# A change to a kernel

A Trainium2 kernel in Tile. Each change is traced through the code before it is run; then its result is given, and at the end why.

## The inputs

From the reference program:

~~~python
kernel_name = 'mk_metaformer_d1_conv_nchw256_00edd8'
~~~

The reference program's inputs, by name, type and shape:

~~~text
x: float32 [4, 256, 32, 32]
L0_conv_norm_w: float32 [256]
L0_conv_norm_b: float32 [256]
L0_conv_skip_scale: float32 [1]
L0_conv_m_inw: float32 [4, 256, 64]
L0_conv_m_convw: float32 [4, 128, 4]
L0_conv_m_convb: float32 [4, 128]
L0_conv_m_xpw: float32 [4, 36, 128]
L0_conv_m_dtw: float32 [4, 128, 4]
L0_conv_m_dtb: float32 [4, 128]
L0_conv_m_alog: float32 [4, 128, 16]
L0_conv_m_d: float32 [4, 128]
L0_conv_m_outw: float32 [4, 64, 128]
L0_conv_qdw_w: float32 [4, 64, 3]
L0_conv_qdw_b: float32 [4]
L0_conv_qpw_w: float32 [4, 4, 1]
L0_conv_qpw_b: float32 [4]
L0_conv_rdw_w: float32 [256, 1, 3]
L0_conv_rdw_b: float32 [256]
L0_conv_rpw_w: float32 [256, 256, 1]
L0_conv_rpw_b: float32 [256]
L0_conv_fdw_w: float32 [512, 1, 3]
L0_conv_fdw_b: float32 [512]
L0_conv_fpw_w: float32 [256, 512, 1]
L0_conv_fpw_b: float32 [256]
L0_conv_lc_w: float32 [256, 1, 3]
L0_conv_lc_b: float32 [256]
L0_conv_attn_inw: float32 [768, 256]
L0_conv_attn_inb: float32 [768]
L0_conv_attn_outw: float32 [256, 256]
L0_conv_attn_outb: float32 [256]
L0_conv_lgn_w: float32 [256]
L0_conv_lgn_b: float32 [256]
L0_conv_fc_w: float32 [256, 512]
L0_conv_fc_b: float32 [256]
L0_conv_dwc_w: float32 [256, 1, 3, 3]
L0_conv_dwc_b: float32 [256]
L0_conv_proj_w: float32 [256, 256]
L0_conv_proj_b: float32 [256]
L0_ffn_Wg: float32 [256, 8]
L0_ffn_bg: float32 [8]
L0_ffn_W1: float32 [8, 256, 1024]
L0_ffn_b1: float32 [8, 1024]
L0_ffn_W2: float32 [8, 1024, 256]
L0_ffn_b2: float32 [8, 256]
~~~

## The kernel

This version passes the check below. Parts that the changes do not touch are left out, as marked.

~~~python
# ... lines 1 to 4 stand in the diff
from concourse.bass import ds, ts
from concourse.masks import make_identity
from concourse._compat import with_exitstack
F32 = mybir.dt.float32
AF = mybir.ActivationFunctionType
ALU = mybir.AluOpType
AX = mybir.AxisListType
P = 128
C = 256
NC2 = C // P
HH = WW = 32
N = HH * WW
HALF = 512
NB, DM, DIN, DS, DTR, KC = 4, 64, 128, 16, 4, 4
NHEAD, HD = 8, 32
NE, DFF = 8, 1024
NHC = DFF // P
_VECS = [
    ("norm_w", 2), ("norm_b", 2), ("lgn_w", 2), ("lgn_b", 2), ("fc_b", 2), ("dwc_b", 2),
    ("proj_b", 2), ("rdw_b", 2), ("rpw_b", 2), ("fdw_b", 4), ("fpw_b", 2), ("lc_b", 2),
    ("attn_outb", 2), ("qpw_b", 2), ("skip", 1), ("convb", NB), ("dtb", NB), ("dskip", NB),
    ("qk_b", 8), ("qdw_b", 1), ("convw", NB * KC), ("alog", NB * DS), ("rdw_w", 6),
    ("fdw_w", 12), ("lc_w", 6), ("dwc_w", 18), ("b1", NE * NHC),
]
_AT = {}
_ncol = 0
for _n, _k in _VECS:
    _AT[_n] = _ncol
    _ncol += _k
# ... lines 34 to 39 stand in the diff
    B = args[0].shape[0]
    fpool = ctx.enter_context(tc.tile_pool(name="flag", bufs=1))
    sums = fpool.tile([P, 2, B * 4], F32, name="sums")
    bad = fpool.tile([1, 1], mybir.dt.int32, name="bad")
    network(tc, *args, sums=sums, bad=bad)
    again = nc.values_load(
        bad[0:1, 0:1], min_val=0, max_val=1, skip_runtime_bounds_check_because="0 or 1"
    )
    with tc.If(again > 0):
        network(tc, *args)
@with_exitstack
def network(
    ctx: ExitStack,
    tc: tile.TileContext,
    x: bass.AP,
    vecs: bass.AP,
    inwT: bass.AP,
    xpwT: bass.AP,
    dtwT: bass.AP,
    moutT: bass.AP,
    qdwT: bass.AP,
    qpwT: bass.AP,
    rpwT: bass.AP,
    fpwT: bass.AP,
    wqkT: bass.AP,
    wvT: bass.AP,
    vbias: bass.AP,
    aoutT: bass.AP,
    fcT: bass.AP,
    projT: bass.AP,
    Wg: bass.AP,
    bg: bass.AP,
    W1: bass.AP,
    W2: bass.AP,
    b2: bass.AP,
    out: bass.AP,
# ... lines 76 to 82 stand in the diff
    psum = ctx.enter_context(tc.tile_pool(name="psum", bufs=8, space=bass.MemoryType.PSUM))
    def ps_tile(name):
        return psum.tile([P, HALF], F32, tag="ps", name=name)
    dram = ctx.enter_context(tc.tile_pool(name="x1_dram", bufs=1, space=bass.MemoryType.DRAM))
    XD = [dram.tile([P, NC2, N], F32, name=f"XD_{b}") for b in range(B)]
    XL = [dram.tile([P, NC2, N], F32, name=f"XL_{b}") for b in range(B)]
    V = cpool.tile([P, NCOL], F32, name="V")
    nc.scalar.dma_start(V, vecs)
    def col(name, i=0, rows=slice(0, P)):
# ... lines 92 to 98 stand in the diff
    nc.gpsimd.memset(eps6, 1e-6)
    eps5 = cpool.tile([P, 1], F32, name="eps5")
    nc.gpsimd.memset(eps5, 1e-5)
    eps11 = cpool.tile([P, 1], F32, name="eps11")
    nc.gpsimd.memset(eps11, 1e-11)
    one = cpool.tile([P, 1], F32, name="one")
    nc.gpsimd.memset(one, 1.0)
    experts = Experts(
# ... lines 107 to 112 stand in the diff
        name="act2", bufs=17
    ) as act2, tc.tile_pool(name="steps", bufs=2) as actd, tc.tile_pool(
        name="steps4", bufs=6
    ) as acts, tc.tile_pool(name="rows", bufs=3) as actc, tc.tile_pool(
        name="small", bufs=1
    ) as small, tc.tile_pool(
        name="spread", bufs=2, space=bass.MemoryType.DRAM
    ) as spread:
        def load(ap, name, eng):
            t = wp.tile(list(ap.shape), F32, name=name)
            eng.dma_start(t, ap)
            return t
        inwT_s = load(inwT, "inwT_s", nc.scalar)
        xpwT_s = load(xpwT, "xpwT_s", nc.scalar)
        moutT_s = load(moutT, "moutT_s", nc.scalar)
        qdwT_s = load(qdwT, "qdwT_s", nc.gpsimd)
        qpwT_s = load(qpwT, "qpwT_s", nc.gpsimd)
# ... lines 130 to 163 left out
        for co in range(NC2):
            for ci in range(NC2):
                nc.tensor.matmul(
                    prp[:, co : co + 1], projT_s[:, ci, ts(co, P)], col("norm_b", ci),
# ... lines 168 to 172 left out
        for ci in range(NC2):
            nc.vector.tensor_scalar(
                projT_s[:, ci, :], projT_s[:, ci, :], col("norm_w", ci), None, ALU.mult
# ... lines 176 to 184 left out
        for c in range(NC2):
            nc.tensor.matmul(
                fbp[:, 0:1], ones_mean, col("fc_b", c), start=(c == 0), stop=(c == NC2 - 1)
# ... lines 188 to 192 left out
        ones = experts.every
# ... lines 194 to 196 left out
        nc.vector.tensor_reduce(quads, ident.rearrange("p (s g) -> p g s", s=4), AX.X, ALU.add)
# ... lines 198 to 206 left out
        def weights():
            for n in range(NB):
# ... lines 209 to 211 left out
                nc.vector.tensor_tensor(
                    diag, ident.rearrange("p (a d) -> p a d", a=1).to_broadcast([P, KC, P]),
# ... lines 214 to 227 left out
            for n in range(NB):
                xp = ps(f"xpw_{n}")
                nc.tensor.transpose(xp[0:DTR, 0:P], xpwT_s[:, n, 0:DTR], ident)
                xpw = a2(f"xpw_s_{n}", DTR)
                nc.scalar.copy(xpw[:, 0:P], xp[0:DTR, 0:P])
# ... lines 233 to 235 left out
                nc.scalar.copy(wdt[:, n, :], wd[:, 0:P])
# ... lines 237 to 252 left out
            nc.gpsimd.memset(t[:, :, 0:1], 0.0)
            nc.gpsimd.memset(t[:, :, N + 1 : N + 2], 0.0)
            return t
        def a4(name):
            return act4.tile([P, N], F32, tag="a4", name=name)
        def a2(name, rows=P):
            return act2.tile([rows, HALF], F32, tag="a2", name=name)
        def half(h):
            return ts(h, HALF)
        def log_exp():
            nc.scalar.preload_act_table_set(LOG_EXP)
        def root(r, var, eps, scale=1.0):
            nc.scalar.activation(r, var, AF.Ln, bias=eps, scale=scale)
            nc.scalar.activation(r, r, AF.Exp, scale=-0.5)
        def product(name, w, co, chunks):
            out = ps(name)
            for ci, chunk in enumerate(chunks):
# ... lines 270 to 275 stand in the diff
            for ci, chunk in enumerate(chunks):
# ... lines 277 to 282 stand in the diff
            for at in range(len(items) + lag):
# ... lines 284 to 290 stand in the diff
            nc.scalar.activation(
                dst[:, c, :], src[:, c_src, 0:N], AF.Identity, bias=bias, scale=col(w, 3 * wi)
            )
            yield 1
            for k in (1, 2):
                nc.vector.scalar_tensor_tensor(
                    dst[:, c, :], src[:, c_src, k : k + N], col(w, 3 * wi + k), dst[:, c, :],
                    ALU.mult, ALU.add,
                )
                yield 1
        def depthwise3_pe(name, dst, src, w, at, bias):
            diags = []
            def diagonals(c):
                for k in range(3):
                    diags.append(small.tile([P, P], F32, tag="diag", name=f"dg_{name}_{c}_{k}", bufs=4))
                    nc.scalar.activation(
                        diags[-1], ident, AF.Copy, scale=col(w, 3 * (at + c) + k)
                    )
            def taps(item):
                c, h = item
                out = ps(f"{name}_{c}_{h}")
                for k in range(3):
                    nc.tensor.matmul(
                        out, diags[3 * c + k], src[:, c, ds(k + h * HALF, HALF)],
                        start=(k == 0), stop=(k == 2),
                    )
                if item == (0, 1):
                    diagonals(1)
                return out
            diagonals(0)
            yield 1
            yield from in_turn(
                CO_H, taps,
                lambda item, out: nc.scalar.activation(
                    dst[:, item[0], half(item[1])], out, AF.Identity, bias=col(bias, at + item[0])
                ),
            )
# ... lines 328 to 331 left out
        def normalised(b):
            xn = XN[b] = act8.tile([P, NC2, N + LEFT], F32, tag="a8", name=f"xn_{b}")
            nc.gpsimd.memset(xn[:, :, 0:LEFT], 0.0)
            def part(c, h):
                return xn[:, c, ds(LEFT + h * HALF, HALF)]
            nc.sync.dma_start(xn[:, :, LEFT:], x[b].rearrange("(c p) n -> p c n", p=P))
            yield 4
            def centre(h, mean):
                for c in range(NC2):
                    nc.vector.tensor_tensor(part(c, h), part(c, h), mean, ALU.subtract)
            yield from in_turn(
                range(2), lambda h: column_mean(f"mean_{b}_{h}", [part(c, h) for c in range(NC2)]),
                centre,
            )
            r1, r2 = a4(f"r1_{b}"), a4(f"r2_{b}")
            for h in range(2):
                sq = [a2(f"sq_{b}_{h}_{c}") for c in range(NC2)]
# ... lines 349 to 355 stand in the diff
                root(r2[:, half(h)], var, eps11, scale=1.0 + 1e-5)
                yield 1
            for c in range(NC2):
                xl = a4(f"xl_{b}_{c}")
                nc.gpsimd.tensor_tensor(xl, xn[:, c, LEFT:], r1, ALU.mult)
                yield 1
                nc.vector.tensor_tensor(xn[:, c, LEFT:], xn[:, c, LEFT:], r2, ALU.mult)
                yield 1
                nc.sync.dma_start(XL[b][:, c, :], xl)
                nc.gpsimd.tensor_scalar(
                    xn[:, c, LEFT:], xn[:, c, LEFT:], col("norm_w", c), col("norm_b", c),
                    ALU.mult, ALU.add,
                )
                yield 1
        T = {}
        LEAD = 3
        NSTEP = GS * GD
# ... lines 373 to 389 left out
        def copy_z(b, n, h):
            if h == 0:
                T[b, n, "z"] = a4(f"z_{b}_{n}")
            nc.scalar.copy(T[b, n, "z"][:, half(h)], T[b, n, h, "zp"])
        def silu(b, n):
            u = T[b, n, "u"] = a4(f"u_{b}_{n}")
            for h in range(2):
                nc.scalar.activation(
                    u[:, half(h)], T[b, n, h, "up"], AF.Silu, bias=col("convb", n)
# ... lines 399 to 407 left out
        def softplus(b, n, h):
            dtp = T[b, n, h, "dtp"]
            low = T[b, n, h, "low"] = a2(f"low_{b}_{n}_{h}")
            over = T[b, n, h, "over"] = a2(f"over_{b}_{n}_{h}")
            nc.scalar.activation(low, dtp, AF.Abs, bias=col("dtb", n))
            nc.scalar.activation(over, dtp, AF.Relu, bias=col("dtb", n))
            nc.scalar.activation(low, low, AF.Exp, scale=-1.0)
            nc.scalar.activation(low, low, AF.Ln, bias=one)
        def sum_dt(b, n, h):
            both = T[b, n, h, "dt"] = actd.tile([P, 2, HALF], F32, tag="dt", name=f"dt_{b}_{n}_{h}")
            nc.gpsimd.tensor_tensor(both[:, 0, :], T[b, n, h, "low"], T[b, n, h, "over"], ALU.add)
# ... lines 419 to 429 left out
        def project_c(b, n, h):
            cp = T[b, n, h, "cp"] = ps(f"cp_{b}_{n}_{h}")
            nc.tensor.matmul(
                cp[0:DS], xpwT_s[:, n, DTR + DS :], T[b, n, "u"][:, half(h)], start=True, stop=True
            )
        def copy_c(b, n, h):
            c_rows = a2(f"c_{b}_{n}_{h}", DS)
            nc.scalar.copy(c_rows, T[b, n, h, "cp"][0:DS])
            cd = T[b, n, h, "cd"] = spread.tile([DS, HALF], F32, tag="cd", name=f"cd_{b}_{n}_{h}")
            nc.sync.dma_start(cd, c_rows)
        def spread_c(b, n, h, q):
            t = T[b, n, h, "cs", q] = actc.tile([P, HALF], F32, tag="cs", name=f"cs_{b}_{n}_{h}_{q}")
            for i, r in enumerate(states):
                s = 4 * q + i
                nc.sync.dma_start(t[r], T[b, n, h, "cd"][s : s + 1, :].to_broadcast([32, HALF]))
        def spread_b(b, n, h, q):
            bs = T[b, n, h, "bs", q] = ps(f"bs_{b}_{n}_{h}_{q}")
            for i, r in enumerate(states):
                s = DTR + 4 * q + i
                nc.tensor.matmul(
                    bs[r], xpwT_s[:, n, s : s + 1].to_broadcast([P, 32]),
                    T[b, n, "u"][:, half(h)], start=True, stop=True,
                )
        def decay(b, n, h, i):
            q, g = divmod(i, GD)
            dA = T[b, n, h, "dA", i] = a2(f"dA_{b}_{n}_{h}_{i}")
            nc.scalar.activation(
                dA, T[b, n, h, "dts", g][:, 0, :], AF.Exp, scale=A[:, g, n, q : q + 1]
            )
        def step(b, n, h, i):
            q, g = divmod(i, GD)
            dBu = ps(f"dBu_{b}_{n}_{h}_{i}")
            nc.vector.tensor_tensor(
                dBu, T[b, n, h, "dts", g][:, 1, :], T[b, n, h, "bs", q], ALU.mult
            )
            hs = T[b, n, h, "hs", i] = a2(f"hs_{b}_{n}_{h}_{i}")
            if h == 0 and i == 0:
                T[b, n, "last"] = small.tile([P, NSTEP], F32, tag="last", name=f"last_{b}_{n}", bufs=2)
            last = T[b, n, "last"][:, i : i + 1]
            nc.vector.tensor_tensor_scan(
                hs, T[b, n, h, "dA", i], dBu, 0.0 if h == 0 else last, ALU.mult, ALU.add
            )
            if h == 0:
                nc.gpsimd.tensor_copy(last, hs[:, HALF - 1 : HALF])
            nc.gpsimd.tensor_tensor(hs, hs, T[b, n, h, "cs", q], ALU.mult)
        def sums_of(b, n, h, q):
            if q == 0:
                T[b, n, h, "yp"] = ps(f"yp_{b}_{n}_{h}")
            for g in range(GD):
                nc.tensor.matmul(
                    T[b, n, h, "yp"][ts(g, 32)], quads, T[b, n, h, "hs", q * GD + g],
                    start=(q == 0), stop=(q == GS - 1),
                )
        def gather(b, n, h):
            y = T[b, n, h, "y"] = a2(f"y_{b}_{n}_{h}")
            nc.vector.scalar_tensor_tensor(
                y, T[b, n, "u"][:, half(h)], col("dskip", n), T[b, n, h, "yp"], ALU.mult, ALU.add
            )
            nc.gpsimd.tensor_tensor(y, y, T[b, n, "z"][:, half(h)], ALU.mult)
        def project_out(b, n, h):
            _, rows = where(n)
            op = T[b, n, h, "op"] = ps(f"op_{b}_{n}_{h}")
            nc.tensor.matmul(op[rows], moutT_s[:, n, :], T[b, n, h, "y"], start=True, stop=True)
        def add_skip(b, n, h):
            c, rows = where(n)
            if n == 0 and h == 0:
                XM[b] = a8_padded(f"xm_{b}")
            nc.vector.scalar_tensor_tensor(
                XM[b][rows, c, ds(1 + h * HALF, HALF)], XN[b][rows, c, ds(LEFT + h * HALF, HALF)],
                col("skip", 0, rows), T[b, n, h, "op"][rows], ALU.mult, ALU.add,
            )
        before = {
            2: [(sums_of, GS - 1)], 4: [(gather,)], 6: [(project_out,)], 8: [(add_skip,)],
        }
# ... lines 504 to 516 left out
        def first_part():
# ... lines 518 to 520 left out
            for h in range(2):
                nc.scalar.activation(
                    u[:, half(h)], T[0, 0, h, "up"], AF.Silu, bias=col("convb", 0)
# ... lines 524 to 542 left out
        def scan(at, i, stop):
            b, n, h = parts[at]
            q, g = divmod(i, GD)
            if at > 0:
                for what, *args in before.get(i, ()):
                    if parts[at - 1] not in finished:
                        what(*parts[at - 1], *args)
            if at + 1 < len(parts):
                for what, *args in behind.get(i, ()):
                    if what is not spread_b or not stop:
                        what(*parts[at + 1], *args)
            nb, nn = (b, n + 1) if n + 1 < NB else (b + 1, 0)
            if nb < B:
                for what, *args in group[h].get(i, ()):
                    what(nb, nn, *args)
# ... lines 558 to 571 left out
            part = parts[at]
            finished.add(part)
            sums_of(*part, GS - 1)
            yield 1
            gather(*part)
            yield 2
            project_out(*part)
            yield 1
            add_skip(*part)
            yield 1
        def resume(at):
            spread_b(*parts[at], 0)
            for i in range(LEAD):
                decay(*parts[at], i)
        XM2 = {}
        def convolutions(b):
            xl = XM2[b] = a8_padded(f"xl_{b}")
# ... lines 589 to 595 stand in the diff
            qs, qd = [], []
            for h in range(2):
                qd.append(ps(f"qd_{b}_{h}"))
                for i in range(6):
                    c, k = divmod(i, 3)
                    nc.tensor.matmul(
                        qd[h][0:NB], qdwT_s[:, c, k, :], xm[:, c, ds(k + h * HALF, HALF)],
                        start=(i == 0), stop=(i == 5),
                    )
                    if i % 3 == 2:
                        yield 1
            for h in range(2):
                yield 1 - h
                qs.append(a2(f"qs_{b}_{h}", NB))
                nc.scalar.activation(
                    qs[h], qd[h][0:NB], AF.Identity, bias=col("qdw_b", 0, slice(0, NB))
                )
            yield 1
            def gate(c):
                gp = []
                for h in range(2):
                    gp.append(ps(f"gp_{b}_{c}_{h}"))
# ... lines 618 to 622 left out
            def sigmoid(c, gp):
                gs.append(a4(f"g_{b}_{c}"))
                for h in range(2):
                    nc.scalar.activation(
                        gs[c][:, half(h)], gp[h], AF.Sigmoid, bias=col("qpw_b", c)
                    )
                log_exp()
            yield from in_turn(range(NC2), gate, sigmoid)
# ... lines 631 to 635 left out
            yield from depthwise3_pe(f"rd_{b}", d[1], xm, "rdw_w", 0, "rdw_b")
            def residual(at, r):
                co, h = at
                inner = xm[:, co, ds(1 + h * HALF, HALF)]
                nc.vector.scalar_tensor_tensor(inner, r, col("rpw_b", co), inner, ALU.add, ALU.add)
            yield from in_turn(
# ... lines 642 to 647 left out
            yield from depthwise3_pe(f"fd1_{b}", d[1], xm, "fdw_w", NC2, "fdw_b")
            def mixed(at, r):
                co, h = at
                inner = xl[:, co, ds(1 + h * HALF, HALF)]
                nc.vector.scalar_tensor_tensor(inner, r, col("fpw_b", co), inner, ALU.add, ALU.add)
            yield from in_turn(
# ... lines 654 to 658 left out
            yield from prepared(b)
        def largest(b, g, q, k):
# ... lines 661 to 677 left out
            nc.tensor.transpose(tp[0 : 4 * N // P, 0:P], mneg.rearrange("p i a -> p (i a)"), ident)
            mT = small.tile([4 * N // P, P], F32, tag="mT", name=f"mT_{b}_{g}")
            nc.scalar.copy(mT, tp[0 : 4 * N // P, 0:P])
# ... lines 681 to 689 left out
        def prepared(b):
# ... lines 691 to 701 left out
            yield from in_turn(
                range(NK // 2), values,
                lambda t2, vp: nc.scalar.copy(
# ... lines 705 to 710 left out
            yield from in_turn(
# ... lines 712 to 714 left out
                    [xm2[:, ci, ds(1 + at[2] * HALF, HALF)] for ci in range(NC2)],
                ),
                lambda at, r: nc.scalar.activation(
                    qk[at[0]][:, at[1], half(at[2])], r, AF.Identity,
                    bias=qk_b[:, 2 * at[1] + at[0] : 2 * at[1] + at[0] + 1],
                ),
            )
        def attention(b):
            v8, qk = QKV.pop(b)
            rows = [
                largest(b, g, qk[g][:, 0, :], qk[g][:, 1, :]) if shifted else None
                for g in range(2)
            ]
            yield 1
            steps = [(g, h, kt) for g in range(2) for h in range(2) for kt in range(NK)]
            def logits(g, h, kt):
                q, k = qk[g][:, 0, :], qk[g][:, 1, :]
                sts = [ps(f"st_{b}_{g}_{h}_{kt}_{i}") for i in range(4)]
                for i in range(4):
                    r = ts(i, HD)
                    nc.tensor.matmul(
                        sts[i], k[r, ts(kt, P)], q[r, half(h)], start=True, stop=not shifted
                    )
                    if shifted:
                        nc.tensor.matmul(
                            sts[i], ones[HD * i : HD * i + 1, :],
                            rows[g][HD * i : HD * i + 1, half(h)], start=False, stop=True,
                        )
                es = [a2(f"e_{b}_{g}_{h}_{kt}_{i}") for i in range(4)]
                for i in range(4):
                    nc.scalar.activation(es[i], sts[i], AF.Exp, scale=1.0 / HD**0.5)
                return es
            ahead = logits(*steps[0])
            pairs, accs, ending = [], [None, None], []
            def sum_pair():
                kt, acc, es = pairs.pop()
                for i in range(4):
                    nc.tensor.matmul(
                        acc[ts(i, HD)], ones[:, 0:HD], es[i], start=(kt == 1), stop=(kt == NK - 1)
                    )
            def end_block(g, h, values, total):
                low, out = a2(f"low_{b}_{g}_{h}"), OT[b][g][:, half(h)]
                nc.vector.tensor_copy(low, total)
                nc.vector.tensor_copy(out, values)
                yield
                for q in range(2):
                    quarter = low[:, ts(q, HALF // 2)]
                    nc.vector.reciprocal(quarter, quarter)
                    yield
                nc.vector.tensor_tensor(out, out, low, ALU.mult)
                if not shifted:
                    at = (2 * b + g) * 2 + h
                    nc.vector.tensor_reduce(sums[:, 0, at : at + 1], low, AX.X, ALU.min)
                    yield
                    nc.vector.tensor_reduce(sums[:, 1, at : at + 1], low, AX.X, ALU.max)
            for at, (g, h, kt) in enumerate(steps):
                es = ahead
                if at + 1 < len(steps):
                    ahead = logits(*steps[at + 1])
                if kt == 0:
                    accs = [ps(f"av_{b}_{g}_{h}_{w}") for w in range(2)]
                for i in range(4):
                    nc.tensor.matmul(
                        accs[0][ts(i, HD)], v8[:, kt, ts(4 * g + i, HD)], es[i],
                        start=(kt == 0), stop=(kt == NK - 1),
                    )
                if pairs:
                    sum_pair()
                    if kt == 0:
                        next(ending[0])
                if kt % 2 == 0:
                    first = es
                else:
                    for i in range(4):
                        nc.vector.tensor_tensor(first[i], first[i], es[i], ALU.add)
                    pairs.append((kt, accs[1], first))
                    if ending and next(ending[0], ending) is ending:
                        ending.pop()
                if kt == NK - 1:
                    assert not ending
                    ending.append(end_block(g, h, *accs))
                if at == len(steps) - 3:
                    T["attended", b] = True
                yield 1
            sum_pair()
            for _ in ending.pop():
                yield 1
        def local(b):
            yield 3
            XLOC[b] = a8(f"xloc_{b}")
            for c in range(NC2):
                yield from depthwise3(XLOC[b], c, XM2[b], c, "lc_w", c, col("lc_b", c))
            del XM2[b]
        def mixing(b):
            xloc, oT = XLOC.pop(b), OT.pop(b)
            xglo = a8(f"xglo_{b}")
            yield from in_turn(
                CO_H, lambda at: product(
                    f"ao_{b}_{at[0]}_{at[1]}", aoutT_s, at[0],
                    [oT[ci][:, half(at[1])] for ci in range(NC2)],
                ),
                lambda at, r: nc.scalar.activation(
                    xglo[:, at[0], half(at[1])], r, AF.Identity, bias=ob[:, at[0] : at[0] + 1]
                ),
            )
            xc = a8(f"xc_{b}")
            both = (xloc, xglo)
            yield from in_turn(
                CO_H, lambda at: product(
                    f"fc_{b}_{at[0]}_{at[1]}", fcT_s, at[0],
                    [both[ci // 2][:, ci % 2, half(at[1])] for ci in range(4)],
                ),
                lambda at, r: nc.scalar.activation(
                    xc[:, at[0], half(at[1])], r, AF.Identity, bias=fcb[:, at[0] : at[0] + 1]
                ),
            )
            def inverse_deviation(name):
                r = a4(f"r_{name}")
                def squares(h):
                    sq = [a2(f"sq_{name}_{h}_{c}") for c in range(NC2)]
                    for c in range(NC2):
                        nc.scalar.activation(sq[c], xc[:, c, half(h)], AF.Square)
                    return sq
# ... lines 838 to 844 stand in the diff
                yield 1
                for c in range(NC2):
                    nc.vector.tensor_tensor(xc[:, c, :], xc[:, c, :], r, ALU.mult)
                    yield 1
            yield from inverse_deviation(f"lgn_{b}")
            for c in range(NC2):
                nc.scalar.activation(
                    xc[:, c, :], xc[:, c, :], AF.Gelu, bias=col("lgn_b", c), scale=col("lgn_w", c)
                )
            log_exp()
            yield 2
            mv = small.tile([P, NC2, 2], F32, tag="mv", name=f"mv_{b}")
            for c in range(NC2):
                st = small.tile([P, 2, 6], F32, tag="bn", name=f"bn_{b}_{c}", bufs=2)
                for h in range(2):
                    nc.vector.bn_stats(st[:, h, :], xc[:, c, half(h)])
                nc.vector.bn_aggr(mv[:, c, :], st.rearrange("p a b -> p (a b)"))
                yield 1
            rs = small.tile([P, NC2, 2], F32, tag="rs", name=f"rs_{b}")
            root(rs[:, :, 0:1], mv[:, :, 1:2], eps5)
            yield 1
            nc.vector.scalar_tensor_tensor(
                rs[:, :, 1:2], mv[:, :, 0:1], -1.0, rs[:, :, 0:1], ALU.mult, ALU.mult
            )
# ... lines 869 to 881 stand in the diff
                    nc.scalar.activation(
# ... lines 883 to 889 stand in the diff
                    move = at_i.start - to_i.start
                    for h in range(2):
                        lo, hi = max(to_i.start, h * HH // 2), min(to_i.stop, (h + 1) * HH // 2)
                        nc.tensor.matmul(
                            banks[c][h].rearrange("p (i j) -> p i j", j=WW)[
                                :, lo - h * HH // 2 : hi - h * HH // 2, to_j
                            ],
                            diags[c, k], xz[c][:, lo + move : hi + move, at_j],
                            start=(k == 4), stop=(k == 8),
                        )
            for c in range(NC2):
                xz.append(
                    act4.tile([P, HH, WW], F32, tag="a4", name=f"xz_{b}_{c}")
                )
                nc.scalar.activation(
                    xz[c].rearrange("p i j -> p (i j)"), xc[:, c, :], AF.Identity,
                    bias=rs[:, c, 1:2], scale=rs[:, c, 0:1],
# ... lines 907 to 918 stand in the diff
                        )
            yield 1
            xc = xi
            def centre(h, mean):
                for c in range(NC2):
                    nc.vector.tensor_tensor(
                        xc[:, c, half(h)], xc[:, c, half(h)], mean, ALU.subtract
                    )
            xr = a8(f"xr_{b}")
            nc.sync.dma_start(xr, x[b].rearrange("(c p) n -> p c n", p=P))
            yield from in_turn(
                range(2),
                lambda h: column_mean(f"mean_{b}_{h}", [xc[:, c, half(h)] for c in range(NC2)]),
                centre,
            )
            yield from inverse_deviation(f"fin_{b}")
            def residual(at, r):
# ... lines 936 to 938 left out
                    inner, r, prb[:, co : co + 1], inner, ALU.add, ALU.add
                )
            yield from in_turn(
                CO_H, lambda at: product(
                    f"pr_{b}_{at[0]}_{at[1]}", projT_s, at[0],
                    [xc[:, ci, half(at[1])] for ci in range(NC2)],
                ), residual,
            )
            nc.sync.dma_start(XD[b], xr)
            yield from experts.dispatch(
                b, xr, act8.tile(experts.XR, F32, tag="a8", name=f"XR_{b}"), root
            )
        ALL = {
            mybir.EngineType.PE, mybir.EngineType.DVE, mybir.EngineType.Activation,
            mybir.EngineType.Pool, mybir.EngineType.SP,
        }
        running = []
# ... lines 956 to 966 stand in the diff
                        running.remove(one_)
                        break
        def drain():
            while running:
                beat()
        def one_by_one(*what):
            for w in what:
                yield from w
        def whole(b):
            T["whole", b] = True
        PARTS = 2 * NB
        with tc.manual_schedule(engines=ALL):
            log_exp()
# ... lines 980 to 985 stand in the diff
                    stop = b > 0 and p == PARTS // 2 - 1 or at == len(parts) - 1
                    if b == 0 and p == 2:
                        start(normalised(1))
                    if b > 0 and p == 0:
                        start(convolutions(b - 1))
                    for i in range(NSTEP):
# ... lines 992 to 998 stand in the diff
                            one_by_one(attention(b - 1), mixing(b - 1)), finish_part(at),
                            local(b - 1),
                        )
                        if b + 1 < B:
                            start(normalised(b + 1))
                        while not T.get(("attended", b - 1)):
                            beat()
                        resume(at + 1)
            start(finish_part(len(parts) - 1))
            drain()
            whole(B - 1)
            start(convolutions(B - 1))
            drain()
            start(attention(B - 1), local(B - 1))
            drain()
            start(mixing(B - 1))
            drain()
    if not shifted:
        with tc.tile_pool(name="judge", bufs=1) as jp:
            most = jp.tile([P, 1], F32, name="most")
            nc.vector.tensor_reduce(most, sums[:, 1, :], AX.X, ALU.max)
            nc.vector.tensor_scalar(most, most, SPAN, None, ALU.is_ge)
            least = jp.tile([P, 1], F32, name="least")
            nc.vector.tensor_reduce(least, sums[:, 0, :], AX.X, ALU.min)
            nc.vector.tensor_scalar(least, least, 1.0 / SPAN, None, ALU.is_le)
            nc.vector.tensor_tensor(most, most, least, ALU.max)
            any_ = ps_tile("any")
            nc.tensor.matmul(any_[0:1, 0:1], ones_mean[:, 0:1], most, start=True, stop=True)
            nc.vector.tensor_scalar(bad, any_[0:1, 0:1], 0.0, None, ALU.is_gt)
    experts.run()
def queue_behind(tc, ins, other):
    tc.add_manual_dep(
        ins.ins, other.ins.name,
        mybir.DependencyInfo(mybir.DependencyClass.NoSync, mybir.DependencyReason.DATA),
        reason="order of one queue",
    )
class Experts:
    T = 256
# ... lines 1037 to 1039 left out
    def __init__(self, ctx, tc, psum, XD, b1, ident, eps5, ones_mean, Wg, bg, W1, W2, b2, out):
        nc = self.nc = tc.nc
        self.tc, self.psum, self.XD, self.b1, self.ident, self.eps5 = tc, psum, XD, b1, ident, eps5
        self.W1, self.W2, self.b2, self.out = W1, W2, b2, out
        B = self.B = len(XD)
        T, NT = self.T, self.NT
# ... lines 1046 to 1085 left out
        self.before = m0.tile([P, P], F32, name="before")
# ... lines 1087 to 1097 left out
    def blank_rows(self, at):
        ins = self.nc.scalar.dma_start(
# ... lines 1100 to 1103 left out
        for other in self.sent:
            self.tc.declare_no_dep(ins.ins, other.ins, reason="no two share a row")
        self.sent.append(ins)
    def blank_ends(self):
# ... lines 1108 to 1113 left out
        for e in range(NE):
            self.blank_rows(
                nc.values_load(
                    ends[0:1, e, :], engines=[mybir.EngineType.Activation], min_val=0,
                    max_val=self.SPARE - self.T,
                    skip_runtime_bounds_check_because="made from counts of at most NTOK rows",
# ... lines 1120 to 1128 left out
        at = self.s1(f"at{tagname}")
# ... lines 1130 to 1144 left out
    def dispatch(self, b, X1, XR, root):
# ... lines 1146 to 1150 left out
        for t2 in range(NT // 2):
            raw = bank(f"raw_{b}_{t2}")
            for t in range(2):
                for c in range(NC2):
                    nc.tensor.transpose(
                        raw[:, ds(t * C + c * P, P)], X1[:, c, ts(2 * t2 + t, P)], self.ident
                    )
            yield 1
            nc.scalar.copy(
# ... lines 1160 to 1162 left out
            for t in (2 * t2, 2 * t2 + 1):
                st = m0.tile([P, 6], F32, tag="st", name=f"st_{b}_{t}", bufs=3)
                nc.vector.bn_stats(st, XR[:, t, 0:C])
                nc.vector.bn_aggr(mv[:, t, :], st)
# ... lines 1167 to 1209 left out
        nc.vector.reciprocal(w_1, w_1)
# ... lines 1211 to 1251 left out
        for j in range(2):
            for t in range(NT):
                nc.gpsimd.memset(apart, 0.0)
                ins = nc.gpsimd.indirect_dma_start(
# ... lines 1256 to 1259 left out
                for other in self.sent:
                    tc.declare_no_dep(ins.ins, other.ins, reason="no two share a row")
                self.sent.append(ins)
                yield 2
    def follow(self, ins, others, reason):
# ... lines 1265 to 1267 left out
        for other in others:
            self.tc.add_manual_dep(ins.ins, other.ins.name, kind, reason=reason)
    def tables(self, m1):
        nc, B, T, NTILE, NTOK = self.nc, self.B, self.T, self.NTILE, self.NTOK
# ... lines 1272 to 1324 left out
    def one_tile(self, j, m2, wm):
        nc, tc, psum, T, ROW = self.nc, self.tc, self.psum, self.T, self.ROW
        why = "made from counts of at most NTOK rows"
# ... lines 1328 to 1338 left out
        ins = nc.sync.dma_start(xs, self.XS[ds(row, T), :].rearrange("(t p) c -> p t c", p=P))
        if j == 0:
            self.follow(ins, self.sent, "all rows are in")
            self.loaded = ins
        else:
            queue_behind(tc, ins, self.loaded)
# ... lines 1345 to 1356 left out
        for t in range(2):
            for c in range(NC2):
                nc.tensor.transpose(xp[:, ds(c * T + t * P, P)], xs[:, t, ts(c, P)], self.ident)
# ... lines 1360 to 1395 left out
        for t in range(2):
            nc.vector.tensor_scalar(ys[:, t, :], ys[:, t, :], wgt[:, t, :], None, ALU.mult)
            nc.gpsimd.indirect_dma_start(
# ... lines 1399 to 1402 left out
    def bring_back(self, b, m2):
# ... lines 1404 to 1407 left out
        for j in range(2):
# ... lines 1409 to 1412 left out
            yy.append(y)
        nc.gpsimd.tensor_tensor(yy[0], yy[0], yy[1], ALU.add)
        for c in range(NC2):
            for h in range(2):
                op = self.psum.tile([P, HALF], F32, tag="ps", name=f"o_{b}_{c}_{h}")
                for t in range(NT // 2):
                    nc.tensor.transpose(
                        op[:, ts(t, P)], yy[0][:, h * (NT // 2) + t, ts(c, P)], self.ident
# ... lines 1421 to 1424 left out
def _layout(inp):
    import numpy as np
    g = {k.replace("L0_conv_", "").replace("L0_ffn_", "ffn_"): np.asarray(v) for k, v in inp.items()}
    def T(w):
        return w.T.reshape(-1, P, w.shape[0]).transpose(1, 0, 2)
    def vec(v):
        return v.reshape(-1, P).T
    def taps(w):
        t = w.reshape(w.shape[0] // P, P, -1)
        return t.transpose(1, 0, 2).reshape(P, -1)
    qw, kw, vw = g["attn_inw"][:C], g["attn_inw"][C : 2 * C], g["attn_inw"][2 * C :]
# ... lines 1436 to 1438 left out
    for i, (w, bias) in enumerate(((qw, qb), (kw, kb))):
# ... lines 1440 to 1452 left out
    cols = {k: vec(g[k]) for k in (
        "norm_w", "norm_b", "lgn_w", "lgn_b", "fc_b", "dwc_b", "proj_b", "rdw_b", "rpw_b",
        "fdw_b", "fpw_b", "lc_b", "attn_outb")}
    cols.update(
# ... lines 1457 to 1460 left out
        rdw_w=taps(g["rdw_w"]), fdw_w=taps(g["fdw_w"]), lc_w=taps(g["lc_w"]),
# ... lines 1462 to 1464 left out
    return {
        "x": x.reshape(x.shape[0], C, N),
# ... lines 1467 to 1487 left out
def kernel(**inputs):
    import numpy as _np
    import concourse.bacc as _bacc
    import concourse.tile as _tile
    from concourse.bass_utils import run_bass_kernel_spmd as _run
    nc = _bacc.Bacc("TRN2", target_bir_lowering=False, num_devices=1)
    arrays, args = {}, []
    for name, a in _layout(inputs).items():
        a = _np.ascontiguousarray(a)
        arrays[f"in_{name}_dram"] = a
        args.append(
            nc.dram_tensor(
                f"in_{name}_dram", a.shape, mybir.dt.from_np(a.dtype), kind="ExternalInput"
            ).ap()
        )
    shape = inputs["x"].shape
    args.append(nc.dram_tensor("out_0_dram", (shape[0], C, N), F32, kind="ExternalOutput").ap())
    with _tile.TileContext(nc) as tc:
        kernel_body(tc, *args)
    r = _run(nc, [arrays], core_ids=[0])
    return r.results[0]["out_0_dram"].reshape(shape)
~~~

## The check

Each version is built for the chip and then run in the instruction-level simulator with its race detector on. The run must end, and the outputs must be finite and agree with the reference within bounds. A version can fail by a data race, a semaphore race, a deadlock, NaN or inf, wrong values, a read of memory that it has not written, or a refusal by the build. The simulator fills memory that was never written with NaN and refuses most reads of bytes that still belong to an earlier tile. Tile gives a tile its slot at its first write; tiles of one tag take their slots in the order in which the code first writes them, while other ready work may be reordered; a deadlock over slots is found when the kernel is built.

## Change 1, to the kernel above

~~~diff
--- before.py
+++ after.py
@@ -1,4 +1,5 @@
 from contextlib import ExitStack
+from inspect import isgenerator
 import concourse.bass as bass
 import concourse.tile as tile
 from concourse import mybir
@@ -34,6 +35,44 @@
 NCOL = _ncol
 SPAN = 1e18
 LOG_EXP = "natural_log_exp_and_others"
+class Meter:
+    def __init__(self, engine, cost):
+        self.engine, self.cost, self.us = engine, cost, 0.0
+    def __getattr__(self, name):
+        method = getattr(self.engine, name)
+        def call(*args, **kw):
+            self.us += self.cost(name, *args, **kw)
+            return method(*args, **kw)
+        return call
+def _columns(ap):
+    n = 1
+    for k in ap.shape[1:]:
+        n *= k
+    return n
+def _vector_us(name, *args, **kw):
+    ins = args[1] if name in ("tensor_reduce", "bn_stats") else kw.get("out", args[0] if args else 0)
+    rate = {"tensor_tensor_scan": 2.4e-3, "reciprocal": 6.5e-3}.get(name, 1.2e-3)
+    return 0.06 + rate * _columns(ins)
+def _scalar_us(name, *args, **kw):
+    return 0.15 + 1e-3 * _columns(args[0]) if name in ("activation", "copy") else 0.0
+def _gpsimd_us(name, *args, **kw):
+    if name == "indirect_dma_start":
+        return 1.0
+    return 0.1 + 2e-3 * _columns(args[0]) if name.startswith("tensor") else 0.1
+def _tensor_us(name, out, a, b, **kw):
+    if name == "transpose":
+        return 0.3
+    us = 1.67e-3 * _columns(b)
+    return us / 4 if 32 in (a.shape[0], out.shape[0]) else us
+class Metered:
+    def __init__(self, nc):
+        self.nc = nc
+        self.vector = Meter(nc.vector, _vector_us)
+        self.scalar = Meter(nc.scalar, _scalar_us)
+        self.gpsimd = Meter(nc.gpsimd, _gpsimd_us)
+        self.tensor = Meter(nc.tensor, _tensor_us)
+    def __getattr__(self, name):
+        return getattr(self.nc, name)
 @with_exitstack
 def kernel_body(ctx: ExitStack, tc: tile.TileContext, *args):
     nc = tc.nc
@@ -76,7 +115,7 @@
     sums=None,
     bad=None,
 ):
-    nc = tc.nc
+    nc = Metered(tc.nc)
     shifted = sums is None
     B = x.shape[0]
     cpool = ctx.enter_context(tc.tile_pool(name="consts", bufs=1))
@@ -92,7 +131,7 @@
         at = _AT[name] + i
         return V[rows, at : at + 1]
     ident = cpool.tile([P, P], F32, name="ident")
-    make_identity(nc, ident)
+    make_identity(tc.nc, ident)
     ones_mean = cpool.tile([P, P], F32, name="ones_mean")
     nc.gpsimd.memset(ones_mean, 1.0 / C)
     eps6 = cpool.tile([P, 1], F32, name="eps6")
@@ -107,6 +146,7 @@
         ctx, tc, psum, XD, V[:, _AT["b1"] : _AT["b1"] + NE * NHC], ident, eps5, ones_mean, Wg, bg,
         W1, W2, b2, out,
     )
+    experts.nc = nc
     with tc.tile_pool(name="w_conv", bufs=1) as wp, tc.tile_pool(
         name="act8", bufs=8
     ) as act8, tc.tile_pool(name="act4", bufs=7) as act4, tc.tile_pool(
@@ -270,6 +310,7 @@
                 nc.tensor.matmul(
                     out, w[:, ci, ts(co, P)], chunk, start=(ci == 0), stop=(ci == len(chunks) - 1)
                 )
+                yield 0
             return out
         def column_mean(name, chunks):
             out = ps(name)
@@ -277,6 +318,7 @@
                 nc.tensor.matmul(
                     out, ones_mean, chunk, start=(ci == 0), stop=(ci == len(chunks) - 1)
                 )
+                yield 0
             return out
         def in_turn(items, make, use, lag=2):
             made = []
@@ -284,7 +326,8 @@
                 if at >= lag:
                     use(items[at - lag], made[at - lag])
                 if at < len(items):
-                    made.append(make(items[at]))
+                    one_ = make(items[at])
+                    made.append((yield from one_) if isgenerator(one_) else one_)
                 yield 1
         CO_H = [(co, h) for co in range(NC2) for h in range(2)]
         def depthwise3(dst, c, src, c_src, w, wi, bias):
@@ -349,7 +392,7 @@
                 for c in range(NC2):
                     nc.gpsimd.tensor_tensor(sq[c], part(c, h), part(c, h), ALU.mult)
                 yield 1
-                var = column_mean(f"var_{b}_{h}", sq)
+                var = yield from column_mean(f"var_{b}_{h}", sq)
                 yield 2
                 root(r1[:, half(h)], var, eps6)
                 yield 1
@@ -589,7 +632,8 @@
             nc.sync.dma_start(xl[:, :, 1 : N + 1], XL[b])
             yield 4
             d = [a8(f"d4_{b}_{i}") for i in range(2)]
-            yield from depthwise3_pe(f"fd0_{b}", d[0], xl, "fdw_w", 0, "fdw_b")
+            for c in range(NC2):
+                yield from depthwise3(d[0], c, xl, c, "fdw_w", c, col("fdw_b", c))
             while not T.get(("whole", b)):
                 yield 1
             xm = XM.pop(b)
@@ -838,7 +882,7 @@
                 for h in range(2):
                     sq = squares(h)
                     yield 1
-                    var = column_mean(f"var_{name}_{h}", sq)
+                    var = yield from column_mean(f"var_{name}_{h}", sq)
                     yield 2
                     root(r[:, half(h)], var, eps5)
                     yield 1
@@ -869,13 +913,10 @@
             yield 1
             xi = a8(f"xi_{b}")
             xz = []
-            order = [
-                [(c, k) for k in ks]
-                for c in range(NC2) for ks in ((4, 0), (1, 2), (3, 5), (6, 7), (8,))
-            ]
+            order = [(c, k) for c in range(NC2) for k in (4, 0, 1, 2, 3, 5, 6, 7, 8)]
             diags, banks = {}, {}
             def diagonals(at):
-                for c, k in order[at] if at < len(order) else ():
+                for c, k in order[at : at + 1]:
                     diags[c, k] = small.tile(
                         [P, P], F32, tag="diag", name=f"dg_{b}_{c}_{k}", bufs=4
                     )
@@ -883,7 +924,7 @@
                         diags[c, k], ident, AF.Copy, scale=col("dwc_w", 9 * c + k)
                     )
             def taps(at):
-                for c, k in order[at]:
+                for c, k in order[at : at + 1]:
                     if k == 4:
                         banks[c] = [ps(f"dw_{b}_{c}_{h}") for h in range(2)]
                     (to_i, at_i), (to_j, at_j) = (edge(d - 1) for d in divmod(k, 3))
@@ -907,12 +948,14 @@
                 )
                 diagonals(c)
                 yield 1
+            diagonals(2)
             for at in range(len(order)):
                 taps(at)
-                diagonals(at + 2)
-                yield 1
-                if at % 5 == 4:
-                    c = at // 5
+                diagonals(at + 3)
+                yield 0
+                if at % 9 == 8:
+                    c = at // 9
+                    yield 2
                     for h in range(2):
                         nc.scalar.activation(
                             xi[:, c, half(h)], banks[c][h], AF.Identity, bias=col("dwc_b", c)
@@ -956,11 +999,16 @@
         tick = 0
         def start(*what):
             running.extend([tick, w] for w in what)
-        def beat():
+        def beat(beside=False):
             nonlocal tick
             tick += 1
+            others = (nc.tensor, nc.scalar, nc.gpsimd)
+            for engine in others:
+                engine.us = max(engine.us, nc.vector.us - 2.0)
             for one_ in list(running):
-                while one_[0] <= tick:
+                while one_[0] <= tick and not (
+                    beside and max(e.us for e in others) > nc.vector.us + 1.0
+                ):
                     try:
                         one_[0] += max(next(one_[1]), 0)
                     except StopIteration:
@@ -980,6 +1028,8 @@
             start(normalised(0), weights())
             drain()
             first_part()
+            for engine in (nc.tensor, nc.scalar, nc.gpsimd):
+                engine.us = nc.vector.us
             for b in range(B):
                 for p in range(PARTS):
                     at = b * PARTS + p
@@ -992,7 +1042,7 @@
                         scan(at, i, stop)
                         if b > 0 and p == 0 and i == 9:
                             whole(b - 1)
-                        beat()
+                        beat(beside=True)
                     if b > 0 and p == PARTS // 2 - 1:
                         drain()
                         start(
~~~

### Trace

**Step 1. The hunks in order.**
- Import of `isgenerator`.
- `Meter`, `Metered` and cost functions: Python wrappers round four engines. No memory is touched.
- `nc = Metered(tc.nc)`; `make_identity(tc.nc, ident)`; `experts.nc = nc`.
- `product` and `column_mean` gain `yield 0`, so calls return generators. They use tag `ps`, 8 banks.
- `in_turn` runs a generator result through `yield from`.
- Three sites: `var = yield from column_mean(...)` twice, and `depthwise3` replacing `depthwise3_pe` for `fd0` (tag `diag`, `ps`, one `a8` tile).
- Mixing's depthwise convolution: `order` is flat with 18 entries, one diagonal each, lookahead 3, `diag` bufs=4.
- `beat(beside)`: side work stops when the estimate says so; the scan passes `beside=True`.

**Step 2. Does the wrapper pass calls unchanged?** `call` ends in `return method(*args, **kw)`, so instruction handles survive, as `self.sent.append(ins)` needs. `us`, `engine` and `cost` are real attributes, so `__getattr__` is not entered for them. `nc.sync`, `nc.values_load` and similar go through `Metered.__getattr__` to the real object.

**Step 3. Can a cost function raise?** `_tensor_us(name, out, a, b, **kw)` needs three positional operands; each printed `matmul` and `transpose` gives them. `_scalar_us` reads `args[0]` only for `activation` and `copy`, positional in every printed call; `preload_act_table_set` and `dma_start` cost 0. `_vector_us` reads `args[1]` for `tensor_reduce` and `bn_stats`: `tensor_reduce(quads, ident.rearrange(...), AX.X, ALU.add)` has it. Other vector calls use `out=` or `args[0]`. `gpsimd.memset` takes the 0.1 branch. Calls in left-out lines cannot be checked.

**Step 4. Is any generator result used as a tile?** `column_mean` printed callers are two `in_turn` lambdas and two `yield from` lines. `product` appears only in lambdas given to `in_turn` in the printed lines. There `made.append((yield from one_) if isgenerator(one_) else one_)` stores the returned `out`, so `use` receives the bank. `taps` and `gate` are not generators and take the other branch. The left-out heads of the `rpw`, `fpw` and `qk` sites end in the same `in_turn` form.

**Step 5. Does `in_turn` hold more banks?** At item 2: `use(items[0])` comes first, then item 2 is made. Live are items 1 and 2, as before. A suspension halfway through `product` leaves a group open in its own bank, and another task's matmul goes to another tile. The PSUM page of the Trainium skill puts the clearing by `first_mm` on the bank written, so an open group in a different bank keeps its bits.

**Step 6. Is `fd0` the same arithmetic?** Old: `diags[3*c+k]` scaled by `col("fdw_w", 3*(0+c)+k)`, source `src[:, c, ds(k + h*512, 512)]`, bias `col("fdw_b", c)`. New, c=1: `activation(dst[:,1,:], src[:,1,0:1024], Identity, bias, scale=col("fdw_w", 3))`, then k=1 and 2 with `col("fdw_w", 4)`, `col("fdw_w", 5)` over `src[:,1,1:1025]` and `2:1026`. The padded tile has 1026 columns, whose ends `gpsimd.memset` zeroes, and the DMA from `XL[b]` fills the middle. All operands are SBUF. The read-modify-write on `dst` is ordered by Tile's tracking. Values agree.

**Step 7. Mixing's diagonals by hand.** Before the loop `diagonals(0)`, `(1)`, `(2)`: three slots. Trip 0: `taps(0)` is (0,4), opens both banks with `start=True`; then `diagonals(3)` takes the fourth slot. Trip 1: `taps(1)` uses diagonal 1; `diagonals(4)` needs a fifth tile and takes the slot of diagonal 0, whose matmuls were traced in trip 0. Trip 8: tap (0,8) has `stop=True`; `diagonals(11)` reuses slot 7 mod 4. `at % 9 == 8` gives c=0, and both halves are evacuated. Trip 9 opens `banks[1]`. Trip 15: `diagonals(18)` is an empty slice. Trip 17 evacuates c=1. Four live at most, and `order` keeps 4 first and 8 last.

**Step 8. Can two users of `diag` overlap and lock its four slots?** Convolutions write three diagonals in `diagonals(0)`. If mixing held three future ones then, ACT would wait for a PE matmul placed behind matmuls that need ACT. Mixing of b-1 is started behind attention at the end of p=3 of b; convolutions of b start at the next p=0. The first PE depthwise user there is now `rd`, after `while not T.get(("whole", b))`, set at i=9 of that part, and after the gates. The removal of `fd0`'s PE form moves the first overlap later. Between lie parts 4 to 7 and most of part 0.

**Step 9. Does throttling delay mixing that far?** By the estimates a scan step costs the vector about 1.29 + 0.67 µs, roughly 31 µs a part. Mixing has about 80 matmuls of 0.855 µs, near 68 µs, of which those up to the depthwise end are 64, about 55 µs. The scan's own PE work is perhaps half the part, so four parts leave roughly 60 to 70 µs, and mixing's own vector work adds credit. Floor `nc.vector.us - 2.0` and limit `+ 1.0` let work through each beat. The depthwise part should end before `rd`. This is an estimate, because group tables are left out.

**Step 10. Can a producer be late for the scan?** `normalised(1)` starts at p=2 and the scan reads `XN[1]` near p=6. Its Pool work is about 13 µs, against four parts with more than that spare. For later images `normalised(b+1)` starts before `while not T.get(("attended", b - 1)): beat()`, which is not throttled and lasts about 29 beats; `normalised` spans about 25. `finish_part` also completes there. No wait loop depends on a throttled beat.

**Step 11. Other pools and tables.** `a8` has 8 slots; late mixing holds `xi` longer beside `xr` and the next convolutions' tiles. That is the residual risk of a slot deadlock. Activation tables: Gelu and Sigmoid are followed by `log_exp()` with no new yield between, and diagonals use Copy.

**Step 12. Weighing.** No certain fault follows from the printed lines. Values, names, operands and the diagonal count close. What remains is a build deadlock over `a8`, `ps` or `diag` if throttled mixing overlaps convolutions too much. The riskiest new access is the diagonal written three ahead, closed by `taps(at)` preceding `diagonals(at + 3)` with `bufs=4`. The forecast is a pass, with deadlock as the main alternative.

Verdict before the run: it passes the check (chance of passing: 73 in 100).

### Result

The version deadlocked.

~~~text
DeadlockException: Deadlock detected!
Tile cs_1_2_0_3_4375 (needed by I-4376, InstDMACopy from kernel.py::487) is waiting for a slot of tag 'cs' of pool 'rows' (bufs=3); all of that tag's slots are held by cs_1_2_0_0_3378, cs_1_2_0_1_4269, cs_1_2_0_2_4322.
Tile hs_1_2_0_2_4306 (needed by I-4307, InstTensorScalarPtr from kernel.py::45) is waiting for a slot of tag 'a2' of pool 'act2' (bufs=17); all of that tag's slots are held by dA_1_2_0_2_4265, dA_1_2_0_3_4274, dA_1_2_0_4_4288, dA_1_2_0_5_4302, e_0_1_1_4_0_4189, e_0_1_1_4_1_4190, e_0_1_1_4_2_4191, e_0_1_1_4_3_4192, e_0_1_1_6_0_4238, e_0_1_1_6_1_4239, e_0_1_1_6_2_4240, e_0_1_1_6_3_4241, hs_1_2_0_0_4278, hs_1_2_0_1_4292, low_0_1_0_4129, low_1_2_1_4296, over_1_2_1_4297.
If the tiles on a line above must be live at the same time, raise bufs= for their tag or give some of them another tag.
  line 1555, in kernel: with _tile.TileContext(nc) as tc:
~~~

## Trying a fix

On the `a2` line `hs_1_2_0_2` finds all 17 slots held; eight are `e_0_1_1_4` and `e_0_1_1_6`, one is `low_0_1_0`. This is image 0's attention suspended after step 29, where `at == len(steps) - 3` sets `attended`. Steps 30 and 31 would release the tiles, but `beat(beside=True)` withholds them: unthrottled beats charge four activations, about 2.65 µs, to `scalar` each time, far more than `vector` gains. So part p = 4 traces its scan steps first, and in queue order the freeing matmuls likely stand behind `sums_of`, which needs these `hs` tiles. `cs_1_2_0_3` on the other line waits on the same stopped scan. The tail of `attention` must keep one turn per scan step until it ends, and unthrottled beats must leave no debt. Raising `bufs` would not bound the delay.

~~~diff
--- before.py
+++ after.py
@@ -844,4 +844,5 @@
             for _ in ending.pop():
                 yield 1
+            T["summed", b] = True
         def local(b):
             yield 3
@@ -1006,4 +1007,6 @@
             for engine in others:
                 engine.us = max(engine.us, nc.vector.us - 2.0)
+                if not beside:
+                    engine.us = min(engine.us, nc.vector.us)
             for one_ in list(running):
                 while one_[0] <= tick and not (
@@ -1043,5 +1046,7 @@
                         if b > 0 and p == 0 and i == 9:
                             whole(b - 1)
-                        beat(beside=True)
+                        beat(
+                            beside=b == 0 or p != PARTS // 2 or (("summed", b - 1) in T)
+                        )
                     if b > 0 and p == PARTS // 2 - 1:
                         drain()
~~~

Steps 30 and 31 again follow the first two scan steps of part 4, so both `e` groups are freed as in the passing kernel; about six beats finish attention and then throttling returns. The clamp stops old debt from holding mixing back. No tile is added. The remaining risk is a second deadlock: throttled mixing may still meet the next image's convolutions over the 8 `a8` slots or the 7 `a4` slots, which left-out lines decide. A pass is moderately likely. Chance of passing: 66 in 100.

The patched version passed the check.

The pass confirms that the withheld tail of `attention` was the fault, and the patch cures it for the check; it was not run on a chip. The clamp was not tested alone. Given up: throttling of all side work until `summed`. "Steps 30 and 31 would release" is inexact: `e_6` goes with the `sum_pair()` after the loop. "Far more than `vector` gains" is false: about 2.2 µs against 2.65. The `sums_of` order is a guess.

## Why change 1 failed

Two rules decide. By the message, a tile waits while every slot of its tag is held; by the check, tiles of one tag are first written in the order of the code. No e_7 tile holds a slot, so step 30 stands in the code after the blocked hs write.

That write is a DVE scan. Under `manual_schedule` the additions of kt 7 and the last reduction of `low` come behind it on the same queue, so e_6 and `low` stay held. The e_4 tiles need only the PE matmuls of step 30's `sum_pair()`; what holds those back is not in the message.

The lead on ACT is the likely trigger, since `max(engine.us, nc.vector.us - 2.0)` never lowers one; its size was not measured. Before the change the plain `beat()` after each scan step gave attention its turns, so its tail ended within the first beats of the part.

On a chip. The build stops while the instructions are being ordered, so no program exists and nothing reaches a chip.

The trace in hindsight. Step 10 stopped short. "No wait loop depends on a throttled beat" was taken as enough. The step followed the wait loop for `normalised` and `finish_part` but never asked what attention still holds when the loop ends, where `if at == len(steps) - 3` shows that two steps remain.

Step 9 says that the floor and the limit "let work through each beat". That is false: the beats after `hs_1_2_0_0` and `hs_1_2_0_1` gave attention no step. The step estimated only mixing, and one term of the throttle's arithmetic was missing: the lead that unthrottled beats can leave on ACT. Printed costs give attention's share: about 2.65 µs of Exp per step, against DVE additions of 4 x 0.67 µs every second step and about 6.8 µs of `end_block` every eight steps. That is a gain of under half a microsecond a step, yet it adds up against a limit of 1.0, and `local` and `normalised` shift it by their own charges.

Step 12 listed `a8`, `ps` and `diag`, and omitted `a2`, the pool shared by scan and attention. The `a8` risk of step 11 was no fault in either run. The patched version clamps before the tasks run, so the charge of the last unthrottled beat remains.

To carry over. When a change lets a co-routine be held back, list the tiles it holds at each point where it can stop, and add them to what the unheld work needs from the same tag before the holder's next reader is written. Check also the lead that earlier unthrottled work leaves in the throttle's counters.
